# A change to a kernel

A Trainium2 kernel in Tile. Each change is traced through the code before it is run; then its result is given, and at the end why.

## The inputs

From the reference program:

~~~python
kernel_name = 'mk_conv_seq_d2_conv_nchw512_f4ee38'
~~~

The reference program's inputs, by name, type and shape:

~~~text
x: float32 [8, 512, 32, 32]
L0_conv_gn_weight: float32 [512]
L0_conv_gn_bias: float32 [512]
L0_conv_w_qkv: float32 [1536, 512]
L0_conv_b_qkv: float32 [1536]
L0_conv_w_proj: float32 [512, 512]
L0_conv_b_proj: float32 [512]
L1_conv_gamma: float32 [512]
L1_conv_beta: float32 [512]
L1_conv_q_w: float32 [512, 512]
L1_conv_q_b: float32 [512]
L1_conv_k_w: float32 [512, 512]
L1_conv_k_b: float32 [512]
L1_conv_v_w: float32 [512, 512]
L1_conv_v_b: float32 [512]
L1_conv_p_w: float32 [512, 512]
L1_conv_p_b: float32 [512]
~~~

## The kernel

This version passes the check below. Parts that the changes do not touch are left out, as marked.

~~~python
from contextlib import ExitStack
import concourse.bass as bass
import concourse.tile as tile
from concourse import mybir
from concourse.bass import ds, ts
from concourse.masks import make_identity
from concourse._compat import with_exitstack
F32 = mybir.dt.float32
I32 = mybir.dt.int32
AF = mybir.ActivationFunctionType
ALU = mybir.AluOpType
AX = mybir.AxisListType
# ... lines 13 to 27 left out
):
    nc = tc.nc
    B, C, T = x.shape
    KC = C // P
# ... lines 32 to 34 left out
    small = ctx.enter_context(tc.tile_pool(name="small", bufs=3))
# ... lines 36 to 43 left out
    def matmul(*args, **kw):
        tc.keep_in_program_order(nc.tensor.matmul(*args, **kw))
    def transpose(*args):
        tc.keep_in_program_order(nc.tensor.transpose(*args))
# ... lines 48 to 55 left out
    products = {n: dram.tile([C, C], F32, name=f"product_{n}") for n in "mz"}
    weights = {"q": w[0], "k": w[1], "v": w[2], "p": w[3], **products}
    class GroupNorm:
# ... lines 59 to 62 left out
        def half_stats(self, c, half, xh):
            if self.st[c] is None:
                self.st[c] = small.tile([P, 2, 6], F32, tag="bnst", bufs=8, name=f"bnst_{self.uid}_{c}")
            stats = nc.vector.bn_stats(self.st[c][:, half, :], xh)
            if self.pinned:
                tc.keep_in_program_order(stats)
# ... lines 69 to 77 left out
        def group_mean(self, ps):
            mean, var = self.mv[:, :, 0], self.mv[:, :, 1]
            self.over_group(ps, mean)
# ... lines 81 to 83 left out
            nc.vector.tensor_sub(d, mean, self.gmean)
# ... lines 85 to 88 left out
        def affine(self, ps):
# ... lines 90 to 100 left out
        def apply(self, engine, dst, src, c):
            s, b = self.s[:, c : c + 1], self.b[:, c : c + 1]
            if engine is nc.scalar:
                tc.keep_in_program_order(nc.scalar.activation(dst, src, AF.Identity, bias=b, scale=s))
            else:
                engine.tensor_scalar(dst, src, s, b, ALU.mult, ALU.add)
    def left_sums(lo, hi, s124, add, sub):
# ... lines 108 to 110 left out
        steps = [lambda j=j: add(s1[j], a21[j], a22[j]) for j in range(n)]
        steps += [lambda j=j: sub(s2[j], s1[j], a11[j]) for j in range(n)]
        steps += [lambda j=j: sub(a21[j], a11[j], a21[j]) for j in range(n)]
        steps += [lambda j=j: sub(s4[j], a12[j], s2[j]) for j in range(n)]
        return {1: a11, 2: a12, 3: s4, 4: a22, 5: s1, 6: s2, 7: a21}, steps
    def right_sums(lo, hi, t124, sub):
# ... lines 117 to 119 left out
        steps = [lambda j=j: sub(t1[j], b12[j], b11[j]) for j in range(n)]
        steps += [lambda j=j: sub(t2[j], b22[j], t1[j]) for j in range(n)]
        steps += [lambda j=j: sub(b12[j], b22[j], b12[j]) for j in range(n)]
        steps += [lambda j=j: sub(t4[j], b21[j], t2[j]) for j in range(n)]
        return {1: b11, 2: b21, 3: b22, 4: t4, 5: t1, 6: t2, 7: b12}, steps
    def main_path(ctx):
        big = ctx.enter_context(tc.tile_pool(name="big", bufs=NBIG))
        wpool = ctx.enter_context(tc.tile_pool(name="wpool", bufs=3))
        upool = ctx.enter_context(tc.tile_pool(name="upool", bufs=1))
        rpool = ctx.enter_context(tc.tile_pool(name="rpool", bufs=2))
# ... lines 130 to 140 left out
        def acc_tile(name):
            return ps_acc.tile([P, HT], F32, tag="acc", name=name)
# ... lines 143 to 155 left out
            return t
        background = []
        def run_background(n):
            for _ in range(min(n, len(background))):
                background.pop(0)()
        def all_background():
            run_background(len(background))
        tail = []
        def finish():
            while tail:
                tail.pop(0)()
        def wino(uid, mm, done, middle=(6, 2, 5, 7), hooks=(), after=(), back=2, early=None):
            hooks = list(hooks)
            ps, t1, u2, u3 = {}, {}, {}, {}
            bank = {1: "a", 2: "a", 6: "b", 7: "b", 4: "b", 5: "c", 3: "c"}
            def u_tile(what, i):
                return upool.tile([P, HT], F32, tag=f"{what}{i}", bufs=2 if what == "t" else 1, name=f"{what}{i}_{uid}")
            def upper(t, i, what):
                t[i] = u_tile(what, i)
                nc.vector.tensor_add(t[i], ps["b", i], t1[i])
            def step(p):
                n = bank[p]
                for i in range(2):
                    start = (n, i) not in ps
                    if start:
                        ps[n, i] = ps_pools["abc".index(n)].tile([P, HT], F32, tag="ps", name=f"ps{n}{i}_{uid}")
                    mm(p, i, ps[n, i], start)
                    if p == 1:
                        t1[i] = u_tile("t", i)
                        nc.scalar.copy(t1[i], ps["a", i])
                    elif p == 2:
                        done(i, 0, 0, ps["a", i], None)
                    elif p == 6:
                        upper(u2, i, "u")
                    elif p == 7:
                        upper(u3, i, "w")
                        done(i, 1, 1, ps["c", i], u3[i])
                    elif p == 4:
                        if early:
                            early(i, u2[i])
                        done(i, 1, 0, ps["b", i], t1[i])
                    elif p == 3:
                        done(i, 0, 1, ps["c", i], u2[i])
                run_background(back)
                for f in hooks.pop(0) if hooks else ():
                    f()
            step(1)
            finish()
# ... lines 204 to 209 stand in the diff
        def prepare(n):
            t = wpool.tile([P, 7, 2, C // 2], F32, tag="w", name=f"prepare_{n}")
            half = lambda kh, mh: weights[n][ts(kh, C // 2), ts(mh, C // 2)].rearrange("(k p) m -> p k m", p=P)
            f = weight_factors(t)
            for p, kh, mh in ((1, 0, 0), (7, 0, 1), (4, 1, 1), (2, 1, 0)):
                load = nc.sync.dma_start(f[p], half(kh, mh))
                if n == "v":
                    tc.keep_in_program_order(load)
            _, steps = left_sums(
                [(f[1], f[7])], [(f[2], f[4])], (lambda j: f[5], lambda j: f[6], lambda j: f[3]),
                lambda *a: tc.keep_in_program_order(nc.vector.tensor_add(*a)),
                lambda *a: tc.keep_in_program_order(nc.vector.tensor_sub(*a)),
            )
            return t, steps
        def keep(n, t):
            return nc.sync.dma_start(wdram[n], t)
        wdram2 = {n: dram.tile([P, 7, 7, P], F32, name=f"sums2_{n}") for n in "qkmvpz"}
        def second_sums(n, t, engine, pin=lambda ins: ins, inside=True):
            quarter = lambda k, i: t[:, :, k, ts(i, P)]
            a11, a21, a12, a22 = quarter(0, 0), quarter(0, 1), quarter(1, 0), quarter(1, 1)
            if inside:
                s3 = a21
                s1, s2, s4 = (big_tile(f"prepare2_{n}_{i}", (P, 7, P)) for i in range(3))
            else:
                u = wpool.tile([P, 4, 7, P], F32, tag="w", name=f"prepare2_{n}")
                s1, s2, s3, s4 = (u[:, i, :, :] for i in range(4))
            f2 = (a11, a12, s4, a22, s1, s2, s3)
            def store():
                for j, f in enumerate(f2):
                    pin(nc.sync.dma_start(wdram2[n][:, :, j, :], f))
            return lambda p, j: f2[j - 1][:, ORDER.index(p), :], [
                *(
                    lambda dst=dst, x=x, y=y, op=op: tc.keep_in_program_order(engine.tensor_tensor(dst, x, y, op))
                    for dst, x, y, op in (
                        (s1, a21, a22, ALU.add), (s2, s1, a11, ALU.subtract), (s3, a11, a21, ALU.subtract),
                        (s4, a12, s2, ALU.subtract),
                    )
                ),
                store,
            ]
        def keep2(n, t):
            for f in second_sums(n, t, nc.gpsimd, inside=False)[1]:
                f()
        twice = {n: [(n, 0), (n, 1)] for n in wdram2}
# ... lines 254 to 266 stand in the diff
                    i = n[1]
                    t = t[:, : 4 - i]
                    pin(nc.sync.dma_start(t, wdram2[n[0]][:, 4 * i : 4 + 3 * i]))
                else:
                    t = t.rearrange("p (i k m) -> p i k m", i=7, k=2)
                    pin(nc.sync.dma_start(t, wdram[n]))
                loaded.append((n, t))
        def weight_part(n):
            name, t = loaded.pop(0)
            assert name == n
            return t
        def weight(n):
            return weight_factors(weight_part(n))
        def image_factors(h, uid, sub=nc.vector.tensor_sub):
            tiles = [pair_tile(f"t{i}_{uid}") for i in (1, 2, 4)]
            halves = lambda t: (t[:, :HT], t[:, HT:])
            return right_sums(
                [halves(t) for t in h[:2]], [halves(t) for t in h[2:]],
                [lambda j, t=t: t[:, j, :] for t in tiles], sub,
            )
        def by_channel(wf, hf, uid, done, **kw):
            def mm(p, i, ps, start):
# ... lines 289 to 294 stand in the diff
                dst = out[oc][:, ts(c, HT)]
                if u is None:
                    nc.scalar.activation(dst, ps, AF.Identity, bias=bias[:, oc : oc + 1])
                else:
                    nc.vector.scalar_tensor_tensor(dst, ps, bias[:, oc : oc + 1], u, ALU.add, ALU.add)
            return done
        def channel_tiles(name):
            return [big_tile(f"{name}_{c}") for c in range(KC)]
        def conv(wf, hf, bias, name, **kw):
            out = channel_tiles(name)
            by_channel(wf, hf, name, biased(out, bias), **kw)
            return out
        def inner_factors(hf, uid, pin=lambda ins: ins, engine=nc.gpsimd):
            f, steps = {}, []
            for p in ORDER:
                t = big_tile(f"inner{p}_{uid}", (P, 4, 2 * P))
                t1, t2, t3, t4 = (t[:, i, :] for i in range(4))
                b11, b12, b21, b22 = (hf[p][k][:, ts(i, 2 * P)] for k in range(2) for i in range(2))
                f[p] = {1: b11, 2: b21, 3: b22, 4: t4, 5: t1, 6: t2, 7: t3}
                def make(engine=engine, ops=((t1, b12, b11), (t2, b22, t1), (t3, b22, b12), (t4, b21, t2))):
                    for dst, x, y in ops:
                        pin(engine.tensor_tensor(dst, x, y, ALU.subtract))
                steps.append(make)
            return f, steps
        def query_factors(f, uid):
            t = big_tile(f"inner_{uid}", (P, 4, 2 * P))
            s1, s2, s3, s4 = (t[:, i, :] for i in range(4))
            a11, a21, a12, a22 = (f[k][:, ts(i, 2 * P)] for k in range(2) for i in range(2))
            for dst, x, y, op in (
                (s1, a21, a22, ALU.add), (s2, s1, a11, ALU.subtract), (s3, a11, a21, ALU.subtract),
                (s4, a12, s2, ALU.subtract),
            ):
                tc.keep_in_program_order(nc.gpsimd.tensor_tensor(dst, x, y, op))
            return {1: a11, 2: a12, 3: s4, 4: a22, 5: s1, 6: s2, 7: s3}
        def inner_steps(uid, parity, k, mm, add, y, x, extra, after7, final, early=(), defer=None, flush=None, between=(), order=None):
            ps, tmp = {}, {}
            def bank(n):
                ps[n] = ps_pools["abc".index(n)].tile([P, 2, 2 * P], F32, tag="ps", name=f"ps{n}_{uid}")[:, :k, :]
            def keep_tmp(what, tag):
                tmp[what] = upool.tile([P, 2, 2 * P], F32, tag=f"{tag}{parity}", name=f"{what}_{uid}")[:, :k, :]
                return tmp[what]
            def put(dst, n, at):
                if x is None:
                    (d,) = dst
                    nc.scalar.copy(d, ps[n])
                else:
                    add(dst, ps[n], x(*at))
            def step(j):
                if j == 1:
                    bank("a")
                    mm(ps["a"], 1, True)
                    bank("b")
                    nc.scalar.copy(ps["b"], ps["a"])
                elif j == 6:
                    mm(ps["b"], 6, False)
                    put([keep_tmp("u2", "u")], "b", (0, 1))
                    while flush:
                        flush.pop(0)()
# ... lines 353 to 357 left out
                elif j == 5:
                    bank("c")
# ... lines 360 to 370 left out
                elif j == 4:
                    mm(ps["b"], 4, False)
                    if defer is None:
                        put(y(1, 0), "b", (1, 0))
                    else:
                        add(y(1, 0), ps["b"], x(1, 0), (0,))
                        defer.append(lambda: add(y(1, 0), ps["b"], x(1, 0), (1,)))
                    extra(1, 0, True, True)
                run_background(1)
            def run():
                if order is None:
                    step(1)
                    finish()
                    steps = [6, 5, *between, 2, 7] if between else [6, 2, 5, 7]
                else:
                    three, four, *rest = tail
                    tail.clear()
                    steps = [{-3: three, -4: four}.get(j, j) for j in order] + rest
                for g in early:
                    g()
                for j in steps:
# ... lines 392 to 394 left out
                tail.extend([lambda: step(3), lambda: step(4)])
                tail.extend(final)
            return step, run
        def conv2(n, f, bias, name, hooks=(), after=(), by_tokens=False, alone=False, own=None):
            out = channel_tiles(name)
            hooks = list(hooks)
# ... lines 401 to 407 left out
            def add(dst, ps, x, parts=None):
                n = max(len(dst), len(x))
                pin = (lambda ins: ins) if parts is None or 0 in parts else tc.keep_in_program_order
                for i in range(n) if parts is None else parts:
# ... lines 412 to 417 left out
                    else:
                        pin(nc.vector.tensor_add(d, psi, xi))
# ... lines 420 to 422 left out
            def biased_half(i, c):
                if bias is not None:
                    for r in range(2):
                        oc = 2 * i + r
                        t = out[oc][:, ts(c, HT)]
                        tc.keep_in_program_order(nc.scalar.activation(t, t, AF.Identity, bias=bias[:, oc : oc + 1]))
            def pair(s, products, y, x, final, **kw):
                def written(r, cc):
                    to = blocks(y, r, cc)
                    if s < 3 or bias is None:
# ... lines 433 to 438 left out
                def mm(ps, j, start):
                    for i, p in enumerate(products):
                        wt = weight_of(i, j)
                        if not by_tokens:
                            matmul(ps[:, i, :], wt, f[p][j], start=start and i == 0, stop=True, skip_group_check=True)
                            continue
                        for h in range(2):
                            matmul(
                                ps[:, i, ts(h, P)], f[p][j][:, ts(h, P)], wt,
# ... lines 448 to 455 left out
                return inner_steps(
                    f"{name}_{s}", s % 2, len(products), mm, add, written, x and (lambda *at: blocks(x, *at)),
                    extra, hooks[s] if s < len(hooks) else (), final, (), **kw,
                )
            second = []
            load = [] if own else [load_weight]
            weights2 = [] if own else [weight_part((n, 0))]
            pair(0, (1, 5), [(1, 0), (1, 1)], None, [])[1]()
            pair(
                1, (2, 6), [(0, 0), (0, 1)], [(1, 0), (1, 0)], [*load, lambda: biased_half(0, 0)], defer=second,
            )[1]()
            if not own:
                weights2.append(weight_part((n, 1)))
            ahead, end = pair(
                3, (3, 4), [(0, 1), (1, 0)], [(0, 1), (1, 0)], [*load, *after],
# ... lines 471 to 477 left out
        def reciprocals(totals, uid, across, direct=None):
            n = len(totals)
            sums = acc_tile(f"sums_{uid}")[:, : n * 2 * P].rearrange("p (t a b) -> p t a b", t=n, a=2)
            for t in range(n):
                for i in range(4):
                    matmul(
                        sums[ts(i, 32), t, :, :], ones, totals[t][:, :, ts(i, P)],
# ... lines 485 to 488 left out
            line = rpool.tile([P, 2, 2, P], F32, tag="line", bufs=1, name=f"line_{uid}")[:, :n]
            queue = direct or nc.sync
            lines = lambda d: d.rearrange("t j i n -> i (t j) n"), line[0:P:32].rearrange("p t a b -> p (t a) b")
            if direct:
                nc.vector.reciprocal(line, sums)
                queue.dma_start(lines[0](rows), lines[1])
            else:
                nc.vector.tensor_copy(line, sums)
# ... lines 497 to 515 left out
        def attention0(b, q, k, v, a, extra, store=None):
            n = 0
            scaled, totals, behind = [], [], []
            for hp in range(KC):
                for tb in (0, 1) if hp < KC - 1 or store else (1, 0):
# ... lines 521 to 523 left out
                    for s in range(NS):
# ... lines 525 to 532 left out
                        nc.scalar.activation(e, sc, AF.Exp, scale=(C // 8) ** -0.5)
# ... lines 534 to 537 left out
                        es.append(e)
                    for f in extra.pop(0) if extra else ():
# ... lines 540 to 547 left out
                    after = extra.pop(0) if extra else []
# ... lines 549 to 555 left out
                    nc.scalar.copy(dst, av)
                    totals.append(total)
# ... lines 558 to 563 left out
                    direct = store is None and (hp, tb) == (KC - 1, 0)
                    engine = nc.gpsimd if hp == KC - 1 and not direct else nc.vector
                    scaled = []
                    def scale(hp=hp, dst=dst, totals=totals, uid=uid, direct=direct, engine=engine, scaled=scaled):
                        r = reciprocals(totals, uid, False, nc.scalar if direct else None)
                        scaled.append(lambda: tc.keep_in_program_order(engine.tensor_tensor(dst, dst, r, ALU.mult)))
                        if store:
                            scaled.append(lambda: store(hp))
                    totals = []
                    if store and hp == KC - 1:
                        behind.append(scale)
# ... lines 575 to 578 left out
        def scores1(f, gf, gsteps, first, uid, stats):
            scale = C**-0.5
# ... lines 581 to 589 left out
            def more(dst, x, y, r, cc):
                tc.keep_in_program_order(
# ... lines 592 to 596 left out
            def add_up(r, c):
                engine = nc.gpsimd if r == c else nc.vector
                on = lambda *a: lambda: tc.keep_in_program_order(engine.tensor_tensor(*a, ALU.add))
# ... lines 600 to 603 left out
            def product(s, p, y, x, before, small, after7=(), final=()):
                def mm(ps, j, start):
                    for i in range(2):
                        matmul(
                            ps[:, i, :], f[p][j][:, ts(i, P)], g2[p][j], start=start and i == 0, stop=True, skip_group_check=True
                        )
                def extra(r, cc, read, written):
                    if p == 6 and written:
                        more((0, 1), (1, 0), (1, 1), r, cc)
                    if p == 7 and written:
                        more((1, 1), (1, 0), (1, 1), r, cc)
                _, run = inner_steps(
                    f"{uid}_{s}", s % 2, 2, mm, add, lambda *at: blocks(y, *at), x and (lambda *at: blocks(x, *at)),
                    extra, after7, final, [lambda: background.extend(small), *(lambda q=q: factors(q) for q in before)],
                )
                run()
            product(0, 1, (1, 0), None, [2], stats[:3] + gsteps[:2])
            product(1, 2, (0, 0), (1, 0), [5], gsteps[2:4], (), [lambda: exps(0, 0)])
            product(2, 5, (1, 1), None, [6, 4], gsteps[4:] + stats[3:5])
            product(3, 6, (1, 0), (1, 0), [7, 3], [])
            product(4, 7, (1, 0), (1, 0), [], stats[5:7])
            product(5, 3, (0, 1), (0, 1), [], stats[7:10] + add_up(0, 0), [lambda: exps(1, 1)], [lambda: exps(0, 1)])
            product(
# ... lines 627 to 631 left out
            on = lambda *a: lambda: tc.keep_in_program_order(nc.gpsimd.tensor_tensor(*a))
            steps = [
# ... lines 634 to 639 left out
            return total, {p: [x[:, i, :] for x in fs[p] for i in range(2)] for p in fs}, steps
        def values1(b, zf, ef, r, xt, uid, hooks):
            last = b == B - 1
            def mm(p, i, ps, start):
                cut = 2 if last and (p, i) == (3, 1) else 1
                for part in range(cut):
                    cols = ts(part, HT // cut)
                    for k in range(4):
                        matmul(
                            ps[:, cols], zf[p][i][:, ts(k, P)], ef[p][k][:, cols],
                            start=start and k == 0, stop=k == 3, skip_group_check=True,
                        )
            def added(xh, o, oc, pin=lambda ins: ins):
                pin(nc.vector.scalar_tensor_tensor(xh, o, obias[1][:, oc : oc + 1], xh, ALU.add, ALU.add))
            def early(i, u):
                xh = xt[i][:, ts(1, HT)]
                nc.vector.tensor_mul(u, u, r[:, 1, :])
                added(xh, u, i)
            def done(i, row, c, ps, u):
                oc = 2 * row + i
                xh = xt[oc][:, ts(c, HT)]
                dst = out[b, oc * P : (oc + 1) * P, ts(c, HT)]
                if last and (row, c) == (0, 1):
                    cut = 2 if i == 1 else 1
                    for part in range(cut):
                        cols = ts(part, HT // cut)
                        nc.vector.tensor_mul(ps[:, cols], ps[:, cols], r[:, c, cols])
                        nc.vector.tensor_add(xh[:, cols], ps[:, cols], xh[:, cols])
                        nc.sync.dma_start(dst[:, cols], xh[:, cols])
                    return
                o = acc_tile(f"o_{uid}_{oc}_{c}") if (row, c) == (1, 1) else ps
                if u is not None:
                    nc.vector.tensor_add(o, ps, u)
                pin = tc.keep_in_program_order if (row, c) == (0, 0) else lambda ins: ins
                pin(nc.vector.tensor_mul(o, o, r[:, c, :]))
                added(xh, o, oc, pin)
                nc.sync.dma_start(dst, xh)
            wino(f"av_{uid}", mm, done, middle=(2, 5, 6, 7), hooks=hooks, back=4, early=early if last else None)
        def norm_hooks(norm, uid):
            return [
                [], [all_background], [lambda: norm.group_mean(acc_tile(f"gmean_{uid}")[:, :KC])],
                [lambda: norm.affine(acc_tile(f"gvar_{uid}")[:, :KC])],
            ]
        def by_head(v):
            return lambda s, head: v[head // 2][:, s * P + head % 2 * 64 : s * P + head % 2 * 64 + 64]
        def raw(n, i):
            ts_ = [pair_tile(f"raw{n}_{h}") for h in range(2)]
            for kc in range(KC):
                nc.sync.dma_start(ts_[kc // 2][:, kc % 2, :], w[i, ts(kc, P), :])
            return [ts_[kc // 2][:, kc % 2, :] for kc in range(KC)]
        def ps_tile(n, name):
            return acc_tile(name) if n == "acc" else ps_pools["abc".index(n)].tile([P, HT], F32, tag="ps", name=name)
        def spread(f, n):
# ... lines 693 to 721 stand in the diff
            for kc in range(KC):
                for i, (m, vec) in enumerate(lhs):
                    matmul(ps[32 * i : 32 * i + 1, :], pcol(vec, kc), m[kc], start=(kc == 0), stop=(kc == KC - 1))
            row = big_tile("bias_rows")
            rows = dram.tile([n, C], F32, name="bias_rows_dram")
            for i in range(n):
                nc.vector.tensor_copy(row[32 * i : 32 * i + 1, :C], ps[32 * i : 32 * i + 1, :])
            nc.sync.dma_start(rows, row[0 : 32 * n : 32, :C])
            cols = const.tile([P, n, KC], F32, name="bias_cols")
            for i in range(n):
                nc.sync.dma_start(cols[:, i, :], rows[i].rearrange("(c p) -> p c", p=P))
            return [cols[:, i, :] for i in range(n)]
        def prologue():
            ident.append(rpool.tile([P, 2, 2, P], F32, tag="line", bufs=1, name="ident")[:, 0, 0, :])
            make_identity(nc, ident[0])
            raw_k = raw("k", 5)
            raw_q = raw("q", 4)
            h0 = [load_x(0, c, "h0") for c in range(KC)]
            first = {n: prepare(n) for n in "qk"}
# ... lines 741 to 747 stand in the diff
            hf, steps = image_factors(h0, "h0_0")
            def normed():
                norm.affine(acc_tile("gvar_0_0")[:, :KC])
                for c in range(KC):
                    norm.apply(nc.scalar if c % 2 else nc.gpsimd, h0[c], h0[c], c)
            product(
                wq, wk, "m", {6: lambda: norm.group_mean(acc_tile("gmean_0_0")[:, :KC]), 8: normed},
            )
            for f in first["q"][1]:
                f()
            inner, ih = inner_factors(hf, "h0_0", tc.keep_in_program_order)
            background.extend([*steps, *first["k"][1], ih[6], *ih[:6]])
            q = conv(weight_factors(first["q"][0]), hf, pcols("bq0"), "q0_0", middle=(2, 5, 6, 7), back=4)
            finish()
            all_background()
            wv = natural(raw_v, "v", ("a", "acc"))
            wk2, k_sums = second_sums("k", first["k"][0], nc.vector)
            for f in k_sums[:4]:
                f()
            bias = bias_products([(wk, "bq1"), (raw_p, "bv1"), (raw_p0, "bv0")])
            norm1, x1, made = GroupNorm(0, "0_1", halves=True), [load_x(1, c, "x1") for c in range(KC)], {}
            for f in (k_sums[4], *first["v"][1]):
# ... lines 770 to 776 stand in the diff
                for f in made[n][1]:
                    f()
            wv2, v_sums = second_sums("v", first["v"][0], nc.gpsimd)
            _, q_sums = second_sums("q", first["q"][0], nc.gpsimd)
            k = conv2(
                "k", inner, None, "k0_0",
                [v_sums, [*q_sums, lambda: ready("m")], [], [lambda: sum_up("m")]], own=wk2,
            )
            m_sums = second_sums("m", made["m"][0], nc.gpsimd)[1]
            v = conv2(
# ... lines 787 to 803 stand in the diff
                ],
            }
            return by_head(v), q, k, norm1, later
        psum_pools("first", 2)
        v, q, k, norm0, later = prologue()
        spills = {}
        def load_again(b, c, what):
            t = big_tile(f"{what}_{b}_{c}")
            nc.sync.dma_start(t, spills[b][c])
            return t
        def begun(load, norm, b, what):
            t = [None] * KC
            def start(c):
                t[c] = load(b, c, what)
            return (
                t, [lambda c=c: start(c) for c in range(KC)],
                [lambda c=c: norm.apply(nc.scalar, t[c], t[c], c) for c in range(KC)],
            )
        here = lambda *t: tc.keep_in_program_order(nc.vector.tensor_sub(*t))
        def factors_ahead(h, loads, applies, uid):
            made, hooks = {}, [[] for _ in range(5)]
            def begin():
                for f in loads:
                    f()
                hf, t = image_factors(h, uid, here)
                made["inner"], inner = inner_factors(hf, uid)
                hooks[1] += applies[:1]
                hooks[2] += [applies[1], inner[0], *t[:2]]
                hooks[3] += [*applies[2:], inner[1], *t[2:]]
                hooks[4] += [*inner[2:4], lambda: background.extend(inner[4:])]
            hooks[0].append(begin)
            return hooks, made
        def projection(b, af, xt, hooks=()):
            norm = GroupNorm(1, f"1_{b}", pinned=b > 0)
            stats, rest = [], []
            def residual(i, r, c, ps, u):
                oc = 2 * r + i
                xh = xt[oc][:, ts(c, HT)]
                tc.keep_in_program_order(
                    nc.vector.scalar_tensor_tensor(xh, ps, obias[0][:, oc : oc + 1], xh, ALU.add, ALU.add)
                )
                if (r, c) == (1, 1):
                    rest.append(lambda: tc.keep_in_program_order(nc.vector.tensor_add(xh, xh, u)))
                elif u is not None:
                    nc.vector.tensor_add(xh, xh, u)
                stats.append(lambda: norm.half_stats(oc, c, xh))
                if c == 1 - r:
                    stats.append(lambda: norm.end_stats(oc))
            def add_rest():
# ... lines 853 to 858 left out
            by_channel(
                weight("p"), af, f"p_{b}", residual, middle=(5, 6, 7, 2), hooks=[[], [], hooks, [], [add_rest]],
                after=[load_weight, store],
            )
            return norm, stats
        def projection2(b, inner, hooks):
            norm = GroupNorm(1, f"1_{b}", halves=True)
            y = conv2("p", inner, obias[0], f"p_{b}", hooks, alone=True)
# ... lines 867 to 875 left out
            _, _, (mean,), (affine,) = norm_hooks(norm, f"1_{b}")
            return xt, {
                0: [lambda c=c: residual(c) for c in range(KC)], 1: stats[:2], 3: [*stats[2:], store], 4: [mean],
                5: [affine], 7: applies[:2], 9: applies[2:],
            }
        def values(b, f, hooks=()):
            norm = None
            if b + 1 < B:
                norm = GroupNorm(0, f"0_{b + 1}", pinned=b == 1)
                if b == 1:
                    xs = []
                    hooks = [*hooks, *([[]] * (4 - len(hooks)))]
                    hooks[0] = [*hooks[0], lambda: xs.extend(load_x(2, c, "ahead") for c in range(KC))]
                    for i in range(2):
                        hooks[i + 2] = [*hooks[i + 2], *(lambda c=c: norm.stats(c, xs[c]) for c in (2 * i, 2 * i + 1))]
                else:
                    for c in range(KC):
                        background.append(lambda c=c: norm.stats(c, load_x(b + 1, c, "ahead")))
            v = conv2("v", f, None, f"v0_{b}", hooks, by_tokens=True)
            return by_head(v), norm
        def keys_and_queries(b, f, norm, loads, factors, q_hooks):
            mean, affine = [], []
            if norm:
                mean.append(lambda: norm.group_mean(acc_tile(f"gmean_0_{b + 1}")[:, :KC]))
                affine.append(lambda: norm.affine(acc_tile(f"gvar_0_{b + 1}")[:, :KC]))
            k = conv2("k", f, None, f"k0_{b}", [[all_background, *mean], loads, affine, factors])
            q = conv2("q", f, pcols("bq0"), f"q0_{b}", q_hooks)
            return q, k
        def layer1_scores(b, inner, hooks=()):
            g = conv2("m", inner, ubias, f"g1_{b}", hooks)
            stiles = [pair_tile(f"sg{i}_{b}") for i in (1, 2, 4)]
            halves = lambda t: (t[:, :HT], t[:, HT:])
            gf, gsteps = left_sums(
                [halves(t) for t in g[:2]], [halves(t) for t in g[2:]], [lambda j, t=t: t[:, j, :] for t in stiles],
                lambda *a: tc.keep_in_program_order(nc.vector.tensor_add(*a)),
                lambda *a: tc.keep_in_program_order(nc.vector.tensor_sub(*a)),
            )
            return gf, gsteps
        def layer1_rest(b, inner, gf, gsteps, stats, hooks, ahead):
            first = query_factors(gf[1], f"1_1_{b}")
            total, ef, esteps = scores1(inner, gf, gsteps, first, f"1_{b}", stats)
            state = {}
            def sums():
                state["r"] = reciprocals([total], f"1_{b}", True, nc.sync)
            z = conv2(
                "z", inner, None, f"z1_{b}", [hooks[0], [*hooks[1], *esteps[:2]], [*hooks[2], sums], [*hooks[3], *esteps[2:]]],
                after=[lambda: [f() for f in zsteps[:4]], lambda: background.extend(zsteps[4:])], by_tokens=True,
            )
            all_background()
            xt = [load_again(b, c, "x") for c in range(KC)]
            stiles = [pair_tile(f"sz{i}_{b}") for i in (1, 2, 4)]
            halves = lambda i, h: (z[i][:, ts(h, HT)], z[2 + i][:, ts(h, HT)])
            zf, zsteps = left_sums(
                [halves(i, 0) for i in range(2)], [halves(i, 1) for i in range(2)],
                [lambda j, t=t: t[:, j, :] for t in stiles],
                lambda *a: tc.keep_in_program_order(nc.vector.tensor_add(*a)),
                lambda *a: tc.keep_in_program_order(nc.vector.tensor_sub(*a)),
            )
            values1(b, zf, ef, state["r"], xt, f"1_{b}", ahead)
        x1, plan = None, {}
        for b in range(B):
# ... lines 937 to 943 stand in the diff
            else:
                h, loads, applies = begun(load_x, norm0, 1, "h0")
                uid = "h0_1"
                for f in loads:
                    f()
                plan = {2 * c + 3: [f] for c, f in enumerate(applies)}
            for i, fs in plan.items():
                extra[i] += fs
            a = channel_tiles(f"a0_{b}")
            hf, t = image_factors(h, uid, here)
            inner, ih = inner_factors(hf, uid, tc.keep_in_program_order)
            V = nc.vector
            af, steps = image_factors(a, f"a_{b}", here)
            if last:
                plan = {9: t[:2], 11: t[2:4], 13: [*t[4:6], *steps[:2]], 15: [*t[6:], *steps[2:4]]}
            else:
                plan = {
                    9: [*t[:2], lambda: ih[0](V)], 11: [*t[2:4], lambda: ih[1](V), lambda: ih[3](V)],
                    13: [lambda: ih[2](V)], 15: t[4:],
                }
            for i, fs in plan.items():
                extra[i] += fs
            psum_pools(f"attention_{b}", 1)
            if last:
                scaled, _ = attention0(b, q, k, v, a, extra)
                for f in steps[4:7]:
                    f()
                psum_pools(f"products_{b}", 2)
                xt = [load_x(b, c, "x") for c in range(KC)]
                for f in ih:
                    f()
                norm1, stats = projection(b, af, xt, [*scaled, steps[7]])
                gf, gsteps = layer1_scores(b - 1, inner)
                _, _, mean, affine = norm_hooks(norm1, f"1_{b}")
                h, loads, applies = begun(load_again, norm1, b, "h1")
                ahead = [loads, *([f] for f in applies)]
                layer1_rest(b - 1, inner, gf, gsteps, stats, [mean, affine, [], []], ahead)
                break
            kept = apool.tile([KC, P, T], F32, tag="kept", name=f"kept_{b}")
            scaled, behind = attention0(b, q, k, v, a, extra, lambda hp: nc.sync.dma_start(kept[hp], a[hp]))
            for f in ih[4:]:
                f()
            psum_pools(f"products_{b}", 2)
            tail.extend(behind)
            if b > 0:
                gf, gsteps = layer1_scores(b - 1, inner)
                h, loads, applies = begun(load_x, norm0, b + 1, "h0")
                ahead, made = factors_ahead(h, loads, applies, f"h0_{b + 1}")
                ahead[0][:0], ahead[3][:0] = scaled[:1], scaled[1:]
# ... lines 993 to 1002 left out
            def factors_of_a():
                af, t = image_factors(again, f"a_{b}")
                f, ia = inner_factors(af, f"a_{b}", tc.keep_in_program_order)
# ... lines 1006 to 1017 left out
        hf, steps = image_factors(h, f"h1_{B - 1}")
        inner, sums2 = inner_factors(hf, f"h1_{B - 1}")
        for f in steps + sums2:
# ... lines 1021 to 1036 left out
        ps = acc_tile("ps_good")
        matmul(ps[0:1, 0:1], both, ones[:, 0:1], start=True, stop=True)
        nc.vector.tensor_scalar(flag, ps[0:1, 0:1], -1.0, float(P), ALU.mult, ALU.add)
    def general_path(b, ctx):
# ... lines 1041 to 1045 left out
        wpool = ctx.enter_context(tc.tile_pool(name="gw", bufs=2))
        ident = qkpool.tile([P, P], F32, tag="ident", name="g_ident")
        make_identity(nc, ident)
        def weight(n):
            t = wpool.tile([P, KC, C], F32, tag="w", name=f"g_w_{n}")
            nc.sync.dma_start(t, weights[n].rearrange("(kc p) o -> p kc o", p=P))
            return t
        def acc_tile(name):
            return ps_acc.tile([P, HT], F32, tag="acc", name=name)
        def normed(layer, xt):
# ... lines 1056 to 1059 left out
            norm.affine(acc_tile(f"g_gvar_{layer}")[:, :KC])
# ... lines 1061 to 1064 left out
        def by_channel(wt, h, biases, name):
            t = [qkpool.tile([P, T], F32, tag=f"{name}{oc}", name=f"g_{name}_{oc}") for oc in range(KC)]
            for oc in range(KC):
                for th in range(2):
                    ps = acc_tile(f"g_ps_{name}_{oc}_{th}")
                    for kc in range(KC):
                        nc.tensor.matmul(
                            ps, wt[:, kc, ts(oc, P)], h[kc][:, ts(th, HT)], start=(kc == 0), stop=(kc == KC - 1)
# ... lines 1073 to 1075 left out
        def by_token(wt, h, name):
            t = qkpool.tile([P, NS, C], F32, tag="v", name=f"g_{name}")
            for s in range(NS):
                ps = acc_tile(f"g_ps_{name}_{s}")
                for kc in range(KC):
                    nc.tensor.matmul(ps, h[kc][:, ts(s, P)], wt[:, kc, :], start=(kc == 0), stop=(kc == KC - 1))
                nc.vector.tensor_copy(t[:, s, :], ps)
            return t
        def softmax_transposed(score, scale, uid):
# ... lines 1085 to 1098 left out
            for g in range(NS // 4):
                pt = acc_tile(f"g_tr_{uid}_{g}")
                for j in range(4):
                    nc.tensor.transpose(pt[:, ts(j, P)], e[:, ts(4 * g + j, P)], ident)
                nc.vector.tensor_copy(eT[:, ts(g, 4), :], pt.rearrange("p (a b) -> p a b", a=4))
# ... lines 1104 to 1112 left out
        for hp in range(KC):
            for t in range(NS):
                ps = acc_tile(f"g_av0_{hp}_{t}")
                for j in range(2):
# ... lines 1117 to 1119 left out
                    eT = softmax_transposed(score, (C // 8) ** -0.5, f"0_{hp}_{t}_{j}")
# ... lines 1121 to 1139 left out
        for t in range(NS):
# ... lines 1141 to 1145 left out
            eT = softmax_transposed(score, C**-0.5, f"1_{t}")
# ... lines 1147 to 1163 left out
def kernel(**inputs):
# ... lines 1165 to 1168 left out
    B, C, H, W = x.shape
    NH, KC = 8, C // P
    w0 = np.asarray(inputs["L0_conv_w_qkv"]).reshape(NH, 3, C // NH, C).transpose(1, 3, 0, 2).reshape(3, C, C)
    b0 = np.asarray(inputs["L0_conv_b_qkv"]).reshape(NH, 3, C // NH).transpose(1, 0, 2).reshape(3, C)
# ... lines 1173 to 1181 left out
    for i, n in enumerate((C // 32, C // 8)):
        for g in range(P // n):
            gmat[i, g * n : (g + 1) * n, g * n : (g + 1) * n] = 1.0 / n
    arrays = {
        "in_x": np.ascontiguousarray(x.reshape(B, C, H * W)),
# ... lines 1187 to 1191 left out
    args = [nc.dram_tensor(n, a.shape, mybir.dt.from_np(a.dtype), kind="ExternalInput").ap() for n, a in arrays.items()]
    args.append(nc.dram_tensor("out", (B, C, H * W), F32, kind="ExternalOutput").ap())
# ... lines 1194 to 1196 left out
    return np.asarray(r.results[0]["out"]).reshape(B, C, H, W)
~~~

## The check

Each version is built for the chip and then run in the instruction-level simulator with its race detector on. The run must end, and the outputs must be finite and agree with the reference within bounds. A version can fail by a data race, a semaphore race, a deadlock, NaN or inf, wrong values, a read of memory that it has not written, or a refusal by the build. The simulator fills memory that was never written with NaN and refuses most reads of bytes that still belong to an earlier tile. Tile gives a tile its slot at its first write; tiles of one tag take their slots in the order in which the code first writes them, while other ready work may be reordered; a deadlock over slots is found when the kernel is built.

## Change 1, to the kernel above

~~~diff
--- before.py
+++ after.py
@@ -204,6 +204,7 @@
             for p in middle:
                 step(p)
             tail.extend([lambda: step(4), lambda: step(3), *after])
+        pin = tc.keep_in_program_order
         wdram = {n: dram.tile([P, 7, 2, C // 2], F32, name=f"sums_{n}") for n in weights}
         def weight_factors(t):
             return {p: t[:, ORDER.index(p), :, :] for p in range(1, 8)}
@@ -254,13 +255,14 @@
         layer0 = [*twice["v"], *twice["k"], *twice["q"]]
         uses = [*layer0, *twice["p"]]
         for b in range(1, B - 1):
-            uses += [*twice["m"], *twice["z"], *layer0, *twice["p"]]
+            m0, m1 = twice["m"]
+            uses += [m0, *([None] * 2 * (b == 1)), m1, *twice["z"], *layer0, *twice["p"]]
         uses += ["p", *twice["m"], *twice["z"]]
         uses += [*twice["m"], *twice["z"]]
         loaded = []
         def load_weight(pin=lambda ins: ins):
-            if uses:
-                n = uses.pop(0)
+            n = uses.pop(0) if uses else None
+            if n is not None:
                 t = wpool.tile([P, 7 * C], F32, tag="w", name=f"w_{n[0]}_{len(uses)}")
                 if isinstance(n, tuple):
                     t = t.rearrange("p (i j m) -> p i j m", i=4, j=7)
@@ -289,6 +291,11 @@
                 for k in range(2):
                     matmul(ps, wf[p][:, k, ts(i, P)], hf[p][k], start=start and k == 0, stop=k == 1, skip_group_check=True)
             wino(uid, mm, done, **kw)
+        def z_factors():
+            t, steps = prepare("z")
+            sums = second_sums("z", t, nc.gpsimd, pin, False)[1]
+            load = lambda: load_weight(pin)
+            return {3: steps, 5: sums[:1], 7: sums[1:2], 9: sums[2:3], 11: sums[3:4], 12: [sums[4], load, load]}
         def biased(out, bias):
             def done(i, r, c, ps, u):
                 oc = 2 * r + i
@@ -693,29 +700,34 @@
             for i in range(n):
                 f(i, nc.scalar.copy if i % 2 else nc.vector.tensor_copy)
         ident = []
-        def natural(wt, nm, banks):
+        def natural(wt, nm, banks, cut=1):
             ts_ = [pair_tile(f"nat{nm}_{h}") for h in range(2)]
             t = [ts_[o // 2][:, o % 2, :] for o in range(KC)]
             pt = [ps_tile(banks[o // 2], f"tr_w{nm}_{o}") for o in range(KC)]
             for kc in range(KC):
                 for o in range(KC):
                     transpose(pt[o][:, ts(kc, P)], wt[kc][:, ts(o, P)], ident[0])
-            spread(lambda o, copy: tc.keep_in_program_order(copy(t[o], pt[o])), KC)
+            for h in range(cut):
+                spread(lambda o, copy: tc.keep_in_program_order(copy(t[o][:, ts(h, C // cut)], pt[o][:, ts(h, C // cut)])), KC)
             return t
-        def product(lhs, rhs, nm, hooks=(), bank="a"):
+        def product(lhs, rhs, nm, hooks=(), banks="aaaa", defer=False):
             hooks = dict(hooks)
             ts_ = [pair_tile(f"prod{nm}_{h}") for h in range(2)]
-            for ic in range(KC):
-                ps = ps_tile(bank, f"ps_w{nm}_{ic}")
+            def part(ic):
+                ps = ps_tile(banks[ic], f"ps_w{nm}_{ic}")
                 for kc in range(KC):
                     matmul(ps, lhs[kc][:, ts(ic, P)], rhs[kc], start=(kc == 0), stop=(kc == KC - 1))
                     if ic * KC + kc in hooks:
                         hooks[ic * KC + kc]()
-                (nc.vector.tensor_copy if nm == "z" and ic == KC - 1 else nc.scalar.copy)(ts_[ic // 2][:, ic % 2, :], ps)
+                nc.scalar.copy(ts_[ic // 2][:, ic % 2, :], ps)
                 if ic % 2:
                     nc.sync.dma_start(
                         products[nm][ts(ic // 2, C // 2), :].rearrange("(kc p) o -> p kc o", p=P), ts_[ic // 2]
                     )
+            for ic in range(KC - defer):
+                part(ic)
+            if defer:
+                tail.append(lambda: part(KC - 1))
         def bias_products(lhs):
             n = len(lhs)
             ps = ps_tile("c", "ps_bias")
@@ -741,7 +753,7 @@
             raw_v, raw_p0, raw_p = raw("v", 6), raw("p0", 3), raw("p", 7)
             first["v"] = prepare("v")
             wk = natural(raw_k, "k", ("a", "b"))
-            wq = natural(raw_q, "q", ("c", "acc"))
+            wq = natural(raw_q, "q", ("c", "acc"), 2)
             norm = GroupNorm(0, "0_0", pinned=True)
             for c in range(KC):
                 norm.stats(c, h0[c])
@@ -770,7 +782,7 @@
                 f()
             for c in range(KC):
                 norm1.stats(c, x1[c])
-            product(wv, raw_p, "z", bank="b")
+            product(wv, raw_p, "z", banks="bbbc", defer=True)
             def ready(n):
                 made[n] = prepare(n)
             def sum_up(n):
@@ -787,17 +799,13 @@
                 "v", inner, None, "v0_0", [m_sums, [], [], []], by_tokens=True, own=wv2,
             )
             p0, p0_steps = prepare("p")
-            t, steps = prepare("z")
-            pin = tc.keep_in_program_order
             load = lambda: load_weight(pin)
-            _, p_sums = second_sums("p", p0, nc.gpsimd, pin, False)
-            _, z_sums = second_sums("z", t, nc.gpsimd, pin, False)
+            p_sums = second_sums("p", p0, nc.gpsimd, pin, False)[1]
             _, _, mean, affine = norm_hooks(norm1, "0_1")
             later = {
-                0: [*mean, *p0_steps], 1: [*affine, p_sums[0]], 2: [p_sums[1]], 3: [p_sums[2], *steps],
-                4: [*p_sums[3:], lambda: pin(keep("p", p0))], 5: z_sums[:1], 6: [load], 7: z_sums[1:2], 9: z_sums[2:3],
-                11: z_sums[3:4], 12: [
-                    z_sums[4], load, load,
+                0: mean, 1: affine, 3: [*p0_steps, lambda: pin(keep("p", p0))], 4: [load], 5: p_sums[:1], 7: p_sums[1:2],
+                9: p_sums[2:3], 11: p_sums[3:4], 12: [
+                    p_sums[4], load, load,
                     lambda: pin(nc.vector.tensor_copy(ubias, bias[0])),
                     lambda: pin(nc.vector.tensor_add(obias[1], bias[1], pcols("bp1"))),
                     lambda: pin(nc.vector.tensor_add(obias[0], bias[2], pcols("bp0"))),
@@ -937,7 +945,7 @@
             extra = [[] for _ in range(2 * 2 * KC)]
             for i, fs in later.items():
                 extra[i] += fs
-            later = {}
+            later = z_factors() if b == 0 else {}
             last = b + 1 == B
             if b > 0:
                 h, uid = x1, f"h1_{b - 1}"
~~~

### Trace

1. Hunks in order.
   - `pin` moves up, before `wdram`.
   - `uses`: for b == 1, two `None` entries stand between the halves of "m". `load_weight` then loads nothing for a `None`.
   - New `z_factors`: `prepare("z")`, `second_sums` with a tile outside, and hooks 3 to 12. It touches `wpool` tag "w" (bufs=3) and DRAM `products["z"]` and `wdram2["z"]`.
   - `natural` gets `cut`, and copies PSUM out in column halves.
   - `product` gets `banks` and `defer`; the last part can go to `tail`.
   - `wq` uses cut 2.
   - Product z uses banks "bbbc", deferred.
   - The prologue's `later` drops z, moves p to slots 3 to 12, and puts the first load at 4.
   - In the batch loop, `later = z_factors() if b == 0 else {}`.

2. `natural`, cut=2: h = 0 and 1 give `ts(h, 256)`, columns 0:256 and 256:512. Together they cover the 512 columns of each of four rows. Operands are PSUM to SBUF fp32 on ScalarE or VectorE, which the PSUM page of the Trainium skill allows. With cut=1 the slice is the whole tile. Closed by `ts(h, C // cut)`.

3. Deferred product: does anything lose or misread part 3?
   - The loop is `range(KC - defer)`, so 0, 1, 2 run at once. Part 3 goes to `tail`, which the q conv's `finish()` had emptied.
   - The next convolution is `conv2("k", ...)`. Its pair 0 has no `order`, so it runs `step(1)` and then `finish()`, which runs part 3.
   - `step(1)` takes banks "a" and "b"; part 3 takes "c", before `bank("c")` at j == 5.
   - `ts_[1]` got its slot in part 2 and its second half is written in part 3, just before the DMA to rows 256:512.
   - `wv` and `raw_p` live longer, but `v_sums` and the output tiles are written after `finish()` in the code, so no new big tile stands ahead of part 3.
   - The hooks default, `()`, contains no index.
   - `prepare("z")` now comes in the batch loop, after both stores to `products["z"]`. Closed.

4. Names: `z_factors` uses `prepare`, `second_sums`, `load_weight` and `pin`, all bound before it is called. The right-hand sides of the p steps in the prologue exist too. `keep("p", p0)` now precedes the second sums. With `inside=False` the sums write only `u`, so `p0` is unchanged and the stored data stays right.

5. Count of loads. Attention 0 makes one at 4 and two at 12. The three convolutions of layer 0 make two each. That is 9 pops: v0 v1 k0 k1 q0 q1 p0 p1 m0. The two pops of the next projection meet the two `None`s. So before batch 1's attention only m0 is held, leaving two of the three slots for z's tile and z's `u`. At 12, the two loads fetch m1 and z0. The load of z0 follows `sums[4]`, the store to `wdram2["z"]`, so its DRAM source is written. The sequence is consistent, provided that z's first tile takes its slot in batch 1.

6. When does z's first tile take its slot? `prepare` issues `load = nc.sync.dma_start(f[p], half(kh, mh))` in its own body, not in a returned closure. `z_factors` runs `t, steps = prepare("z")` in its own body too; of the work on z's tile only `steps` and `sums` are deferred. The loop reads
   `extra[i] += fs` and then `later = z_factors() if b == 0 else {}`,
   before `attention0(b, ...)` of b = 0. So the four DMAs into `prepare_z` stand in the code before attention 0, while the steps that read the tile sit in `later` until b = 1. The tile is held through all of batch 0.

7. Slots of tag "w" by hand, bufs=3. The prologue holds q, k, v. m takes a freed slot after `q_sums`, then `prepare("p")` takes another. After conv k, conv v and `m_sums` the old ones are free, so the live tile is `prepare_p`.
   - Before attention 0: `prepare_z`. Two held.
   - Extra 3: p's steps and keep; `prepare_p` is still needed by `p_sums`.
   - Extra 4: `load` writes w_v half 0. Three held.
   - Extra 5: `p_sums[0]` writes s1 in `prepare2_p`, a fourth tile, also tag "w".
   
   Which of the three can be released first?

8. `prepare_p`: `p_sums[0]` to `[3]` read a21, a22, a11, a12 from it and write into `prepare2_p`. It cannot be released before the blocked tile is written. `prepare_z`: its readers are z's steps at extra 3 of batch 1. Its second sums are pinned on GpSimd, behind `p_sums[0]`. Neither comes free.

9. w_v half 0: could conv v free it while `p_sums[0]` waits? Its readers are pairs 0 and 1 of `conv2("v", ...)`, after attention 0. `p_sums[0]` is pinned through `tc.keep_in_program_order(engine.tensor_tensor(...))` on `nc.gpsimd`. The steps `for f in ih[4:]: f()` come later, pinned on GpSimd, and each first-writes an `inner{p}` tile from `big_tile`. Pair 0 may not need those factors, as ih[0] to ih[3] go to VectorE. Yet its output tiles come from `channel_tiles`, hence `big_tile`, and are first written after them in the code. If they share a tag, which lines left out decide, they wait behind the blocked inner tiles. In that case bank "b" holds TensorE's later products until the output has been taken from it, so the pinned matmuls stop before pair 1 ends. w_v half 0 is then not released either.

10. Does a reordering help? The first writes of tag "w" follow code order: `prepare_z`, w_v half 0, `prepare2_p`. The DMAs of `prepare_z` are not pinned, but the tag order still puts them first. A late z load would therefore also delay w_v half 0 and `prepare2_p`. The passing code had p, z and `prepare2_p` in the three slots, and freed p and `prepare2_p` at 4 before the next two tiles. Here the first load comes at 4, ahead of the sums, so no slot is left. The `None`s act only from the 10th pop and do nothing at this point.

11. Weighing. The deferred product is the riskiest new data path, and it closes at the `finish()` after `step(1)`. The halves of `natural` close as well. The fault met first is the eager `prepare("z")`: three slots hold p, z and v half 0, while `prepare2_p` needs a fourth whose write alone frees p. The only escape is v half 0 released by the next convolution, and the GpSimd order with the big-tile order appears to shut it. The forecast is a deadlock over slots, found at the build. The remaining doubt is the tags in the lines left out.

Verdict before the run: it deadlocks (chance of passing: 7 in 100).

### Result

The version deadlocked.

~~~text
DeadlockException: Deadlock detected!
Tile prepare2_p_868 (needed by I-1177, InstTensorTensor from kernel.py::243) is waiting for a slot of tag 'w' of pool 'wpool' (bufs=3); all of that tag's slots are held by prepare_p_863, prepare_z_869, w_v_90_1156.
If the tiles on a line above must be live at the same time, raise bufs= for their tag or give some of them another tag.
  line 1202, in kernel: with tile.TileContext(nc) as tc:
~~~

## Trying a fix

Steps 6 to 9 found it: `prepare_z_869`, written eagerly by `z_factors()` at `b == 0`, joins `prepare_p_863` and `w_v_90_1156` in the three "w" slots, so `prepare2_p_868` (I-1177) finds none. The call belongs at the top of batch 1.

~~~diff
--- before.py
+++ after.py
@@ -944,7 +944,9 @@
         for b in range(B):
             extra = [[] for _ in range(2 * 2 * KC)]
+            if b == 1:
+                later = z_factors()
             for i, fs in later.items():
                 extra[i] += fs
-            later = z_factors() if b == 0 else {}
+            later = {}
             last = b + 1 == B
             if b > 0:
~~~

Batch 0 then needs p, v half 0 and `prepare2_p`: three slots. In batch 1 the two `None` entries leave m0 alone, so z and `prepare2_z` fit, and the store at 12 frees both before m1 and z0 need them. The risks are a projection weight held past that point by left-out lines, and a fault in the deferred product that the deadlock hid. Both look unlikely. Chance of passing: 83 in 100.

The patched version passed the check.

The pass confirms that moving the `z_factors()` call to `b == 1` removes the slot cycle. It cures the fault for the check and adds no pin, and the two `None` entries now serve their purpose. It moves z's four loads, and with them z's place among the first writes of tag "w", from before attention 0 in the code to before the attention of batch 1. The run tested all hunks together, so it does not single out the deferred product or the column halves, and the patched version was not run on a chip.

## Why change 1 failed

The check's rule decides: a tile takes its slot at its first write, and tiles of one tag are first written in code order. A DMA issued while hooks are being built is such a write, even if every reader waits in a closure. Before the change, p's sums, their store and `keep` were all done by hook 4, so two slots came free before z's second tile at 5 and the first load at 6.

On a chip. The build stops while the instructions are being ordered, so no program exists and nothing reaches a chip.

On a chip. The build stops while the instructions are being ordered, so no program exists and nothing reaches a chip.

The trace in hindsight. Steps 6 and 7 decided it: the eager DMAs in `prepare` and the count of four tiles against bufs=3. Step 8 could have added that the store `p_sums[4]` also reads a11, a12 and a22 from p's tile. Step 9 rested on left-out lines, since the tag of `big_tile` is not printed, and its account of bank "b" was a guess. The message settles its conclusion but not the route. Step 5's count of 9 pops ending at m0 holds, and its proviso is what the patched version supplies. Step 3's deferred product also stands in the patched version, which supports its closing.

To carry over. When work on a slotted tile is moved to a later stage by closures, check which part of its builder runs at the call. A first write issued there, such as a DMA into the tile, takes the slot at that place in the code, while the `tile()` call alone does not. Count the tile among the holders of the tag from that write to its last use, deferred uses included.
